# A change to a kernel

A Trainium2 kernel in raw Bass. Each change is traced through the code before it is run; then its result is given, and at the end why.

## The inputs

From the reference program:

~~~python
kernel_name = 'mk_seq_postln_d1_jaxref_r4_f0de2a'
~~~

The reference program's inputs, by name, type and shape:

~~~text
L0_attn_x: float32 [4, 1024, 256]
L0_attn_time_decay: float32 [256]
L0_attn_time_mix_k: float32 [256]
L0_attn_time_mix_v: float32 [256]
L0_attn_time_mix_r: float32 [256]
L0_attn_time_mix_g: float32 [256]
L0_attn_W_r: float32 [256, 256]
L0_attn_W_k: float32 [256, 256]
L0_attn_W_v: float32 [256, 256]
L0_attn_W_g: float32 [256, 256]
L0_attn_W_o: float32 [256, 256]
L0_attn_ln_gamma: float32 [256]
L0_attn_ln_beta: float32 [256]
L0_ffn_w_gate: float32 [704, 256]
L0_ffn_w_up: float32 [704, 256]
L0_ffn_w_down: float32 [256, 704]
~~~

## The kernel

This version passes the check below. Parts that the changes do not touch are left out, as marked.

~~~python
from contextlib import ExitStack
import concourse.bass as bass
from concourse import mybir
# ... lines 4 to 9 stand in the diff
P = 128
B, T, C = 4, 1024, 256
HEADS, D = 16, 16
HID = 704
BLK = 16
KC = C // P
TPB = T // P
MID = P // 2 - 1
NH = (HID + P - 1) // P
# ... lines 19 to 24 stand in the diff
ROUND = 1.5 * 2.0 ** 22
BELOW = 1.0 - 2.0 ** -23
R, V, G, K = range(4)
# ... lines 28 to 30 left out
FFN = 1
LAG_MAX = 7 + FFN
TAB, LN, LN2, QN = 11, 8, 4, 7
class Tile:
    def __init__(self, b, c, back=0):
        self.b, self.c, self.back = b, c, back
    def count(self, per_tile, more):
        value = self.affine(per_tile * TPB, per_tile * self.c + more)
        return min(value, per_tile * B * TPB) if isinstance(value, int) else value
    def first(self):
# ... lines 41 to 46 stand in the diff
    eng.wait_ge(sem, value)
def tile_at(b, c):
    def tile(lag):
        if isinstance(b, int):
            g = b * TPB + c - lag
            return Tile(g // TPB, g % TPB) if 0 <= g < B * TPB else None
        return Tile(b, (c - lag) % TPB, (c - lag) // TPB)
    return tile
def run_tiles(eng, step, looped, ahead=0, early=None):
    def whole(tile, c=None):
# ... lines 57 to 73 left out
def draining(tile, general):
    return not general and tile(0) is None and tile(1) is None
# ... lines 76 to 81 left out
def build(nc, x, time_decay, mix_k, mix_v, mix_r, mix_g, w_r, w_k, w_v, w_g, w_o, gamma, beta,
          w_gate, w_up, w_down, out):
    with ExitStack() as ctx:
        def sb(name, shape, dt=F32):
            return ctx.enter_context(nc.sbuf_tensor(name, shape, dt))[:]
        def sem(name):
            return ctx.enter_context(nc.semaphore(name))
        bank = [ctx.enter_context(nc.psum_tensor(f"bank{i}", [P, 512], F32))[:] for i in range(8)]
        B_T, B_PA, B_PB, B_S0, B_S1, B_O, B_GATE, B_UP = bank
        w_bank = (B_GATE, B_UP)
        s_bank = (B_PA, B_PB, B_S0, B_S1)
        ident = sb("ident", [P, P])
        block = sb("block", [P, P])
        parity = sb("parity", [P, 2])
        ones = sb("ones", [P, P])
        neg_half = sb("neg_half", [P, 1])
        minus = sb("minus", [P, 1])
        idle = sb("idle", [P, 9])
        mu = sb("mu", [P, 4, KC])
# ... lines 101 to 120 left out
        hid, h_grid, h_mag = (late[:, i * HID:(i + 1) * HID] for i in range(3))
# ... lines 122 to 137 left out
        rv = sb("rv", [P, 4, 2, KC, P])
        r_par = sb("r_par", [P, 2, KC, 2, P])
        v_tok = sb("v_tok", [P, 4, C])
# ... lines 141 to 162 stand in the diff
        rstd = sb("rstd", [P, 3])
# ... lines 164 to 169 stand in the diff
        h_inv = sb("h_inv", [P, HID // BLK])
        xq = sb("xq", [P, TPB, C])
# ... lines 172 to 174 left out
        hq_t = sb("hq_t", [P, 2, NH, P])
# ... lines 176 to 184 left out
        w_tr, w_moved = sem("w_tr"), sem("w_moved")
        q_step = [sem(f"q_step{i}") for i in range(2)]
        q_ready = sem("q_ready")
# ... lines 188 to 196 left out
        o_done, u_done, wo_done, xq_tr, gu_done = (sem("o_done"), sem("u_done"), sem("wo_done"),
# ... lines 198 to 203 stand in the diff
        tanh_ready, x1_ready, x_norm_ready = sem("tanh_ready"), sem("x1_ready"), sem("x_norm_ready")
        x_rstd, y_rstd = sem("x_rstd"), sem("y_rstd")
        x_mean, y_mean = sem("x_mean"), sem("y_mean")
        s_moved, sig_ready, xq_t_ready, h_t_ready = (sem("s_moved"), sem("sig_ready"),
                                                    sem("xq_t_ready"), sem("h_t_ready"))
        s_masked, gate_pow_ready, rstd_ready, rstd2_ready = (
            sem("s_masked"), sem("gate_pow_ready"), sem("rstd_ready"), sem("rstd2_ready"))
        xb_ready, state_ready, xq_ready, hq_ready = (sem("xb_ready"), sem("state_ready"),
                                                    sem("xq_ready"), sem("hq_ready"))
        shifted, mixed, kd_ready, attn_ready, s_added, s_half_ready = (
            sem("shifted"), sem("mixed"), sem("kd_ready"), sem("attn_ready"), sem("s_added"),
            sem("s_half_ready"))
        ln_step, xquant_step, hid_step, hquant_step, ln2_step = (
# ... lines 217 to 226 left out
        def kd_pair(slot, pair):
            a = kd[:, slot, 64 * pair:64 * pair + 64]
            return bass.AP(tensor=a.tensor, offset=a.offset,
                           ap=[list(a.ap[0]), [3 * D, 2], [1, D]])
# ... lines 231 to 284 left out
        def _(pool):
            g = nc.gpsimd
            g.memset(ones, 1.0).then_inc(const_step, 1)
# ... lines 288 to 290 left out
            g.affine_select(out=ident, in_=ones, compare_op=ALU.is_equal, fill=0.0, base=0,
                            pattern=[[-1, P]], channel_multiplier=1).then_inc(const_step, 1)
            g.affine_select(out=block, in_=ones, compare_op=ALU.is_ge, fill=0.0, base=0,
                            pattern=[[-D, P // D], [0, D]], channel_multiplier=1
                            ).then_inc(const_step, 1)
            pool.wait_ge(const_step, 5)
            g.affine_select(out=block, in_=block, compare_op=ALU.is_ge, fill=0.0, base=D - 1,
                            pattern=[[D, P // D], [0, D]], channel_multiplier=-1
                            ).then_inc(const_step, 1)
            g.memset(kd, 0.0).then_inc(zeroed, 1)
            g.memset(down_t, 0.0).then_inc(zeroed, 1)
            for i in range(2):
                g.memset(idle[:, 2 + i:3 + i], 0.0).then_inc(y_stored[i], 1)
            def rstd_of(t, i, general):
# ... lines 305 to 310 left out
                if i:
                    ready = x_norm_ready if i == 1 else rstd2_ready
                    wait(pool, (rstd_ready, x_rstd, y_rstd)[i], t.count(1, 1))
                    if general:
                        g.tensor_tensor(nmr[:, i:i + 1], mv[:, i, 0:1], rstd[:, i:i + 1], ALU.mult
                                        ).then_inc((rstd_ready, x_mean, y_mean)[i], 1)
                        wait(pool, (rstd_ready, x_mean, y_mean)[i], t.count(1, 1))
                        g.tensor_tensor(nmr[:, i:i + 1], nmr[:, i:i + 1], minus, ALU.mult
                                        ).then_inc(ready, 1)
# ... lines 320 to 331 stand in the diff
                    wait(pool, xq_tr, t.count(1, 1 - (2 if general else TPB)))
                    nb = C // BLK
                    g.tensor_tensor(blocks(xq[:, t.c], nb), blocks(x_grid, nb),
                                    per_block(x_scale, nb), ALU.mult).then_inc(xq_ready, 1)
            def step(tile, general):
                ffn = 0 if general else FFN
                t = None if general else tile(3)
# ... lines 339 to 347 stand in the diff
                    wait(pool, mixed, t.count(4, -4))
# ... lines 349 to 356 left out
                if t is not None:
                    if t.first():
                        pool.wait_ge(norm_loaded, 16 * 2)
                    wait(pool, x_in[t.c], t.affine(16, 16))
                    wait(pool, ln_step, t.count(LN, 5 - 2 * LN))
                    g.tensor_tensor(xb[:, t.c % 2], x_tok[:, t.c], beta_b, ALU.add
                                    ).then_inc(xb_ready, 1)
# ... lines 364 to 370 stand in the diff
                t = tile(6 + ffn)
                if t is not None:
                    wait(pool, hquant_step, t.count(QN, QN))
                    wait(pool, h_tr, t.count(1, -1))
                    nb = HID // BLK
                    g.tensor_tensor(blocks(hq[:, t.c % 2, 0:HID], nb), blocks(h_grid, nb),
                                    per_block(h_scale, nb), ALU.mult).then_inc(hq_ready, 1)
# ... lines 378 to 383 stand in the diff
                if not general:
# ... lines 385 to 387 left out
            def dequantize(n):
                w = pieces[n]
                rows, cols = w.shape
                a = q_grid[0:rows, n % 2, 0:cols]
                pool.wait_ge(q_step[n % 2], QN * (n // 2 + 1))
                nb = cols // BLK
                g.tensor_tensor(blocks(w, nb), blocks(a, nb),
                                per_block(q_scale[0:rows, n % 4], nb), ALU.mult).then_inc(q_ready, 1)
            def pad_hidden():
                pool.wait_ge(q_ready, len(pieces))
                g.memset(hq[:, :, HID:HPAD], 0.0).then_inc(zeroed, 1)
                pool.wait_ge(zeroed, 3)
            def early(c):
                if c == 0:
                    for n in range(len(pieces)):
                        dequantize(n)
                    pad_hidden()
            pool.wait_ge(zeroed, 2)
            def run(general):
                if general:
                    pool.wait_ge(tab_step, TAB)
                    g.memset(half_pow, 0.5).then_inc(pow_reset, 1)
                run_tiles(pool, lambda tile: step(tile, general), general,
# ... lines 411 to 414 left out
        def _(act):
# ... lines 416 to 419 left out
            s.activation(decay, edecay, ACT.Exp, scale=-1.0).then_inc(decay_done, 1)
            act.wait_ge(exceeds_ready, 2)
            s.activation(tab_decay, edecay_min, ACT.Exp, scale=-1.0).then_inc(decay_done, 1)
            def move_x(t):
                wait(act, x_tr, t.count(1, 1))
                wait(act, mixed, t.count(4, -4))
                s.copy(x_t[:, t.c % 2, :, 1:P + 1],
                       B_T[:, 0:C].rearrange("p (k n) -> p k n", k=KC)).then_inc(x_moved, 1)
                wait(act, x_moved, t.count(1, 1))
                prev = x_t[:, t.c % 2, :, 2:3] if t.c == 0 else x_t[:, (t.c + 1) % 2, :, P:P + 1]
                s.copy(x_t[:, t.c % 2, :, 0:1], prev).then_inc(x_t_ready, 1)
            move_x(Tile(0, 0))
            s.activation(idle[:, 8:9], td[:, 0:1], ACT.Silu)
            act.wait_ge(ipow_tr, 1)
            s.copy(ipow, B_O[:, 0:C]).then_inc(tabs_moved, 1)
            act.wait_ge(block_mm, 1)
            for p in range(4):
                rows = slice(32 * p, 32 * p + 32)
                s.copy(half_decay[rows], B_S0[rows, 0:C].rearrange("p (k n) -> p k n", k=KC)[:, :, rows]
                       ).then_inc(tabs_moved, 1)
            act.wait_ge(zeroed, 2)
            for i in range(5):
                act.wait_ge(w_tr, i + 1)
                s.copy(proj_t[:, i].rearrange("p k c -> p (k c)"), w_bank[i % 2]).then_inc(w_moved, 1)
# ... lines 444 to 450 left out
            def move_down(half):
                for j in range(half * NH // 2, (half + 1) * NH // 2):
                    act.wait_ge(w_tr, 13 + j + 1)
                    rows = min(P, HID - j * P)
# ... lines 455 to 463 left out
            def early(c, general):
                if general and c == 0:
# ... lines 466 to 468 left out
                    for half in range(2):
                        move_down(half)
# ... lines 471 to 477 stand in the diff
                wait(act, hid_step, t.count(2, i - 1))
                s.activation(sig_h[:, i], B_GATE[:, 0:HH], ACT.Silu).then_inc(sig_ready, 1)
            def normalised(dst, src, i, sem):
                s.activation(dst, src, ACT.Identity, bias=nmr[:, i:i + 1], scale=rstd[:, i:i + 1]
                             ).then_inc(sem, 1)
            def tanh_half(t, done):
                if t is not None:
                    wait(act, done, t.count(1, 1))
# ... lines 486 to 491 stand in the diff
                    wait(act, y_stored[t.c % 2], t.affine(16 * TPB // 2, 16 * (t.c // 2) + 1))
                    normalised(y_out[:, t.c % 2], u2, 2, y_ready)
            def step(tile, general):
                o_used, u_used = (attn_ready, attn_ready) if general else (o_done, u_done)
                ffn, x_slots = (0, 4) if general else (FFN, TPB)
# ... lines 497 to 509 left out
                if t is not None:
                    wait(act, r_v_done, t.count(1, 1))
                    wait(act, o_used, t.count(1, -3))
                    s.copy(rv[:, t.c % 4].rearrange("p a k n -> p (a k n)"), B_PA).then_inc(rv_ready, 1)
                    if not general:
                        wait(act, s_done, t.count(QUADS, -QUADS))
                        for par in range(2):
                            s.activation(r_par[:, t.c % 2, :, par],
                                         B_PA[:, 0:C].rearrange("p (k n) -> p k n", k=KC),
                                         ACT.Copy, scale=parity[:, par:par + 1]
                                         ).then_inc(r_par_ready, 1)
# ... lines 521 to 526 stand in the diff
                if t is not None:
                    score(t, 0)
                    score(t, 1)
                t = tile(5 + ffn)
# ... lines 531 to 535 left out
                    score(t, 3)
# ... lines 537 to 555 stand in the diff
                    wait(act, ln_step, t.count(LN, LN))
                    wait(act, ln2_step, t.count(LN2, 1 - x_slots * LN2))
                    wait(act, xquant_step, t.count(QN, 4 - x_slots * QN))
                    normalised(x1[:, t.c], u, 1, x1_ready)
                t = tile(5 + ffn)
                if t is not None and not drain:
                    gate(t, 1)
                if drain:
# ... lines 564 to 571 left out
        def _(pe):
# ... lines 573 to 645 left out
            def scores_of(t):
# ... lines 647 to 651 left out
                wait(pe, ln2_step, t.count(LN2, 1 - (5 + FFN) * LN2))
                wait(pe, h_t_ready, t.count(2, -8 - 2 * FFN))
                wait(pe, s_moved, t.count(QUADS, 0))
# ... lines 655 to 700 stand in the diff
                        pe.wait_ge(gu_lo_ready, 4)
                    wait(pe, xq_t_ready, t.count(1, 1))
                for b, o in ((B_GATE, 0), (B_UP, HID)):
                    if b is B_GATE:
# ... lines 705 to 710 stand in the diff
                        mm = t_.matmul(b[:, 0:HH], x[:, t.c % 2, k], w[:, k, o + i * HH:o + (i + 1) * HH],
                                       start=(n == 0), stop=(n == len(parts) - 1))
                    mm.then_inc(gate_done if b is B_GATE else gu_done, 1)
            def project_g(t):
                for m in range(KC):
                    for k in range(KC):
                        mm = t_.matmul(B_PB[:, m * P:(m + 1) * P], proj_t[:, G, k, m * P:(m + 1) * P],
                                       mix[:, t.c % 2, G, k], start=(k == 0), stop=(k == KC - 1))
                mm.then_inc(g_done, 1)
# ... lines 720 to 745 left out
            def project_g_k(t, general):
                if general:
                    project_g(t)
                    for m in range(KC):
                        for k in range(KC):
                            mm = t_.matmul(B_PB[:, C + m * P:C + (m + 1) * P],
                                           proj_t[:, K, k, m * P:(m + 1) * P],
                                           mix[:, t.c % 2, K, k], start=(k == 0), stop=(k == KC - 1))
                else:
                    wait(pe, mixed, t.count(4, 4))
                    wait(pe, tanh_ready, t.count(1, 1))
                    for k in range(KC):
                        mm = t_.matmul(B_PB[:, C:2 * C], mix[:, t.c % 2, K, k], proj_t[:, K, k],
                                       start=(k == 0), stop=(k == KC - 1))
                mm.then_inc(g_k_done, 1)
            def project_out(t, general):
                if t is not None:
                    wait(pe, attn_ready, t.count(1, 1))
                    wait(pe, ln_step, t.count(LN, 4 - LN))
                    if not general:
                        wait(pe, s_moved, t.count(QUADS, QUADS + 3))
                    for k in range(KC):
# ... lines 768 to 779 stand in the diff
                    mm.then_inc(xq_tr, 1)
            def transpose_h(t, ffn, general):
                if t is not None:
                    wait(pe, hq_ready, t.count(1, 1))
                    wait(pe, rv_ready, t.count(1, 6 + ffn))
                    if not general:
                        wait(pe, r_par_ready, t.count(2, 12 + 2 * ffn))
                        wait(pe, s_moved, t.count(QUADS, (4 + ffn) * QUADS + 2))
                    wait(pe, tanh_ready, t.count(1, 6 + ffn))
                    wait(pe, kd_ready, t.count(1, 6 + ffn))
                    wait(pe, ln2_step, t.count(LN2, 1 - LN2))
                    for j in range(NH):
                        b = B_PA if j < 4 else B_PB
                        mm = t_.transpose(b[:, (j % 4) * P:(j % 4 + 1) * P],
                                          hq[:, t.c % 2, j * P:(j + 1) * P], ident)
                    mm.then_inc(h_tr, 1)
            def project_down(t):
                if t is not None:
                    for j in range(NH):
                        if j in (0, 4):
                            wait(pe, h_t_ready, t.count(2, 1 + j // 4))
                        mm = t_.matmul(B_PA[:, 0:C], hq_t[:, t.c % 2, j], down_t[:, j],
                                       start=(j == 0), stop=(j == NH - 1))
                    mm.then_inc(down_done, 1)
            def spread_heads(t):
                for hf in range(KC):
                    with pe.Fori(0, D) as j:
                        wait(pe, rv_ready, t.count(1, 1))
                        pe.wait_ge(scan_step, t.count(SCAN * KC * D, SCAN * D * hf) + SCAN * j + 2)
                        for b, i in ((B_S0, 1), (B_S1, 0)):
                            mm = t_.matmul(b[:, 0:P], select, rv[:, t.c % 4, i, hf], start=True, stop=True)
                        mm.then_inc(spread, 1)
            def step(tile, general):
                ffn = 0 if general else FFN
                drain = draining(tile, general)
                t = tile(4)
# ... lines 816 to 822 stand in the diff
                if t is not None and not t.first():
# ... lines 824 to 826 left out
                if not general:
# ... lines 828 to 834 stand in the diff
                    project_g_k(t, general)
# ... lines 836 to 840 left out
                if t is not None:
# ... lines 842 to 849 stand in the diff
                    wait(pe, rv_ready, t.count(1, 1))
# ... lines 851 to 864 stand in the diff
                    project_down(tile(6 + ffn))
# ... lines 866 to 872 left out
        def _(dve):
# ... lines 874 to 879 left out
            def grid(k, src, dst, nb, scale, inv, mag, sem, at):
                rows = src.shape[0]
                s3, d3, m = blocks(src, nb), blocks(dst, nb), mag[0:rows, 0:nb * BLK]
                sc, iv = scale[0:rows, 0:nb], inv[0:rows, 0:nb]
                if k:
                    wait(dve, sem, at(k))
                if k == 0:
                    ins = v.tensor_reduce(sc, s3, AX.X, ALU.max, apply_absolute_value=True)
                elif k == 1:
                    ins = v.tensor_scalar(sc, sc, 1.0 / 6.0, 1e-12, ALU.mult, ALU.max)
                elif k == 2:
                    ins = v.reciprocal(iv, sc)
                elif k == 3:
                    ins = v.scalar_tensor_tensor(d3, s3, -BELOW, per_block(inv[0:rows], nb),
                                                 ALU.mult, ALU.mult)
                elif k == 4:
                    ins = v.tensor_scalar(m.bitcast(I32), dst.bitcast(I32), TWO_UP, ROUND_UP,
                                          ALU.bitwise_and, ALU.bitwise_or)
                elif k == 5:
                    ins = v.scalar_tensor_tensor(dst, m, ROUND, dst, ALU.max, ALU.add)
                else:
                    ins = v.scalar_tensor_tensor(dst, m, ROUND, dst, ALU.max, ALU.subtract)
                ins.then_inc(sem, 1)
# ... lines 903 to 977 left out
            def scan_heads(t):
# ... lines 979 to 981 left out
                for hf in range(KC):
# ... lines 983 to 985 left out
                    with dve.Fori(0, D) as j:
# ... lines 987 to 1004 left out
                        v.tensor_copy(carry, scan_state[:, P - 1:P]).then_inc(scan_step, 1)
                        dve.wait_ge(scan_step, done + SCAN * j + 6)
                        v.tensor_tensor(scan_sum[:, hf], scan_sum[:, hf], scan_out, ALU.add
                                        ).then_inc(scan_step, 1)
            def step(tile, general):
                ffn = 0 if general else FFN
# ... lines 1011 to 1016 stand in the diff
                    if i == (R if general else G):
# ... lines 1018 to 1020 left out
                    for k in range(KC):
                        ins = v.scalar_tensor_tensor(
                            mix[:, t0.c % 2, i, k], shift[:, t0.c % 2, k], mu[:, i, k:k + 1],
# ... lines 1024 to 1044 stand in the diff
                            wait(dve, wo_done, t4.count(1, 1))
                        norm(k, B_S0[:, 0:C], 0, ln_step, t4, 1)
                def norm2(k):
                    if t4 is not None:
                        if k == 0:
                            wait(dve, ln_step, t4.count(LN, 5))
                        norm(k, u, 1, ln_step, t4, 6)
                def norm3(k):
                    if t7 is not None:
                        if k == 0:
                            wait(dve, ln2_step, t7.count(LN2, 1))
                        norm(k, u2, 2, ln2_step, t7, 2)
                def gated(i):
                    if t5 is None:
                        return
                    if i == 0:
                        wait(dve, hquant_step, t5.count(QN, 0))
                    wait(dve, gu_done, t5.count(2, i + 1))
                    wait(dve, sig_ready, t5.count(2, i + 1))
                    v.tensor_tensor(hid[:, i * HH:(i + 1) * HH], sig_h[:, i], B_UP[:, 0:HH], ALU.mult
                                    ).then_inc(hid_step, 1)
# ... lines 1066 to 1109 left out
                moves = t3 is not None and t3.c != TPB - 1 and not general
                def gate_heads():
                    if t3 is not None:
                        wait(dve, o_done, t3.count(1, 1))
# ... lines 1114 to 1128 stand in the diff
                        else:
                            v.tensor_tensor(s_part, part, state[:, t3.c % 2], ALU.add
                                            ).then_inc(s_added, 1)
                    elif i == 1:
                        wait(dve, s_added, t3.affine(TPB - 1, t3.c + 1))
                        v.tensor_tensor(s_half, s_part, half_decay, ALU.mult).then_inc(s_half_ready, 1)
                    else:
                        wait(dve, s_half_ready, t3.affine(TPB - 1, t3.c + 1))
                        v.tensor_tensor(state[:, nt % 2], s_half, half_decay, ALU.mult
                                        ).then_inc(state_ready, 1)
# ... lines 1139 to 1150 left out
                if draining(tile, general):
# ... lines 1152 to 1154 left out
                    norm1(0)
                    hgrid(1)
                    norm1(1)
                    hgrid(2)
# ... lines 1159 to 1166 stand in the diff
                    norm2(0)
                    hgrid(5)
                    norm3(0)
                    norm2(1)
                    hgrid(6)
# ... lines 1172 to 1178 stand in the diff
                    next_state(1)
                    xgrid(1)
                    next_state(2)
                    for k in range(2, QN):
# ... lines 1183 to 1211 left out
                if t0 is not None and t0.b == 0 and t0.c <= 5:
# ... lines 1213 to 1222 left out
                    for k in range(3):
                        norm1(k)
                    for i in (G, R, V, K):
                        mix_of(i)
# ... lines 1227 to 1232 stand in the diff
                    gate_heads()
                    for i in range(3):
                        next_state(i)
                    if c <= 3:
                        weights(c, 3 if c else 0)
                    for k in range(QN):
# ... lines 1239 to 1277 stand in the diff
                xgrid(6)
                gated(1)
            dve.wait_ge(mu_loaded, 16 * 4)
            dve.wait_ge(zeroed, 2)
            def run(general):
                if general:
                    dve.wait_ge(w_tr, 5)
                    v.tensor_reduce(select_row, ident.rearrange("p (h j) -> p j h", j=D), AX.X,
                                    ALU.add).then_inc(select_step, 1)
# ... lines 1287 to 1315 left out
~~~

## The check

Each version is built for the chip and then run in the instruction-level simulator with its race detector on. The run must end, and the outputs must be finite and agree with the reference within bounds. A version can fail by a data race, a semaphore race, a deadlock, NaN or inf, wrong values, a read of memory that it has not written, or a refusal by the build. The simulator fills memory that was never written with NaN and refuses most reads of bytes that still belong to an earlier tile.

## Change 1, to the kernel above

~~~diff
--- before.py
+++ after.py
@@ -4,6 +4,7 @@
 F32 = mybir.dt.float32
 F32R = mybir.dt.float32r
 I32 = mybir.dt.int32
+BF16 = mybir.dt.bfloat16
 ALU = mybir.AluOpType
 ACT = mybir.ActivationFunctionType
 AX = mybir.AxisListType
@@ -19,6 +20,7 @@
 HPAD = NH * P
 HH = HID // 2
 QUADS = HEADS // 4
+SUB = P // 2
 EPS = 1e-5
 TWO_UP = 0x40800000
 ROUND_UP = 0x0B400000
@@ -41,6 +43,9 @@
         return isinstance(self.b, int) and self.b == 0 and self.c == 0
     def affine(self, per_batch, more):
         return self.b * per_batch + (more + per_batch * self.back)
+def handed_on(t, ahead):
+    g = t.b * TPB + t.c + ahead
+    return (TPB - 1) * (g // TPB) + min(g % TPB, TPB - 1)
 def wait(eng, sem, value):
     if isinstance(value, int) and value <= 0:
         return
@@ -141,22 +146,24 @@
         sig_g = sb("sig_g", [P, 2, KC, P])
         gate_pow = sb("gate_pow", [P, 4, KC, P])
         kd = sb("kd", [P, 4, HEADS * 2 * D])
-        scores = sb("scores", [P, 2, HEADS, P])
-        w_in = scores.rearrange("p a h n -> p (a h n)")[:, 0:5 * KC * C].rearrange(
-            "p (i k c) -> p i k c", i=5, k=KC)
+        wide = sb("wide", [P, 5 * KC * C])
+        w_in = wide.rearrange("p (i k c) -> p i k c", i=5, k=KC)
+        scores = wide[:, 0:2 * HEADS * SUB].rearrange("p (a h n) -> p a h n", a=2, h=HEADS)
         zeros = sb("zeros", [P, P])
         s_part = sb("s_part", [P, KC, 2 * D])
         s_half = sb("s_half", [P, KC, 2 * D])
         state = sb("state", [P, 2, KC, 2 * D])
+        state_mid = sb("state_mid", [P, 2, KC, 2 * D])
         attn = sb("attn", [P, 2, KC, P])
         u1 = sb("u1", [P, C])
         u = sb("u", [P, C])
         x1 = sb("x1", [P, TPB, C])
-        select = scores[:, 0, 7]
-        scan_sum = scores[:, 0, 0:KC]
-        scan_kv, scan_state, scan_out = (scores[:, 0, KC + i] for i in range(3))
-        scan_carry = scores[:, 0, 5, 0:KC * D]
-        select_row = scores[:, 0, 6, 0:D]
+        scan = wide[:, 0:8 * P].rearrange("p (h n) -> p h n", h=8)
+        select = scan[:, 7]
+        scan_sum = scan[:, 0:KC]
+        scan_kv, scan_state, scan_out = (scan[:, KC + i] for i in range(3))
+        scan_carry = scan[:, 5, 0:KC * D]
+        select_row = scan[:, 6, 0:D]
         stats = sb("stats", [P, 3, 6])
         mv = sb("mv", [P, 3, 2])
         veps = sb("veps", [P, 3])
@@ -164,6 +171,8 @@
         nmr = sb("nmr", [P, 3])
         x_grid = sb("x_grid", [P, C])
         x_mag = sb("x_mag", [P, C])
+        x_pow = sb("x_pow", [P, C], BF16)
+        h_pow = sb("h_pow", [P, HID], BF16)
         x_scale = sb("x_scale", [P, C // BLK])
         h_scale = sb("h_scale", [P, HID // BLK])
         x_inv = sb("x_inv", [P, C // BLK])
@@ -198,6 +207,7 @@
                                                   sem("xq_tr"), sem("gu_done"))
         h_tr, down_done = sem("h_tr"), sem("down_done")
         g_done, gate_done = sem("g_done"), sem("gate_done")
+        mid_ready = sem("mid_ready")
         x_moved, x_t_ready, rv_ready, v_tok_ready = (
             sem("x_moved"), sem("x_t_ready"), sem("rv_ready"), sem("v_tok_ready"))
         r_par_ready = sem("r_par_ready")
@@ -320,12 +330,16 @@
                     else:
                         g.tensor_scalar(nmr[:, i:i + 1], mv[:, i, 0:1], rstd[:, i:i + 1], -1.0,
                                         ALU.mult, ALU.mult).then_inc(ready, 1)
-            def mask(t, q):
-                wait(pool, s_moved, t.count(QUADS, q + 1))
-                a = scores[:, t.c % 2, 4 * q:4 * q + 4, :]
+            def mask(t, half):
+                wait(pool, s_moved, t.count(QUADS, QUADS))
+                a = scores[half * SUB:(half + 1) * SUB, t.c % 2]
                 g.affine_select(out=a, in_=a, compare_op=ALU.is_ge, fill=0.0, base=0,
-                                pattern=[[0, 4], [1, P]], channel_multiplier=-1
+                                pattern=[[0, HEADS], [1, SUB]], channel_multiplier=-1
                                 ).then_inc(s_masked, 1)
+            def block_scale(t, sc, sem):
+                if t is not None:
+                    wait(pool, sem, t.count(QN, 1))
+                    g.tensor_scalar(sc, sc, 1.0 / 6.0, 1e-12, ALU.mult, ALU.max).then_inc(sem, 1)
             def scale_x(t, general):
                 if t is not None:
                     wait(pool, xquant_step, t.count(QN, QN))
@@ -339,9 +353,12 @@
                 if t is not None:
                     wait(pool, mixed, t.count(4, 12))
                     mask(t, 0)
+                drain = draining(tile, general)
+                shared = not general and not drain
+                if shared:
+                    block_scale(tile(6 + ffn), h_scale, hquant_step)
+                if t is not None:
                     mask(t, 1)
-                    mask(t, 2)
-                    mask(t, 3)
                 t = tile(0)
                 if t is not None:
                     wait(pool, x_t_ready, t.count(1, 1))
@@ -364,7 +381,6 @@
                 t = tile(4)
                 if t is not None:
                     rstd_of(t, 0, general)
-                drain = draining(tile, general)
                 t = tile(7 + ffn)
                 if t is not None and not drain:
                     rstd_of(t, 2, general)
@@ -378,6 +394,8 @@
                 t = tile(7 + ffn)
                 if t is not None and drain:
                     rstd_of(t, 2, general)
+                if shared:
+                    block_scale(tile(5), x_scale, xquant_step)
                 t = tile(4)
                 if t is not None:
                     rstd_of(t, 1, general)
@@ -471,7 +489,7 @@
             def score(t, q):
                 wait(act, s_done, t.count(QUADS, q + 1))
                 wait(act, o_done, t.count(1, -1))
-                src = s_bank[q].rearrange("p (h n) -> p h n", h=4)
+                src = s_bank[q][:, 0:4 * SUB].rearrange("p (h n) -> p h n", h=4)
                 s.copy(scores[:, t.c % 2, 4 * q:4 * q + 4, :], src).then_inc(s_moved, 1)
             def gate(t, i):
                 wait(act, gate_done, t.count(2, i + 1))
@@ -486,6 +504,18 @@
                     wait(act, gate_pow_ready, t.count(1, -1))
                     s.activation(sig_g[:, t.c % 2], B_PB[:, 0:256].rearrange("p (k n) -> p k n", k=KC),
                                  ACT.Tanh, scale=0.5).then_inc(tanh_ready, 1)
+            def rounding_power(t, dst, src, sem):
+                if t is not None:
+                    wait(act, sem, t.count(QN, 4))
+                    s.activation(dst, src, ACT.Abs, scale=2.0 ** 22).then_inc(sem, 1)
+            def move_h(t):
+                if t is not None:
+                    wait(act, h_tr, t.count(1, 1))
+                    wait(act, down_done, t.count(1, -1))
+                    s.copy(hq_t[:, t.c % 2, 0:4], B_PA.rearrange("p (h n) -> p h n", h=4)
+                           ).then_inc(h_t_ready, 1)
+                    s.copy(hq_t[:, t.c % 2, 4:6], B_PB[:, 0:256].rearrange("p (h n) -> p h n", h=2)
+                           ).then_inc(h_t_ready, 1)
             def output(t):
                 if t is not None:
                     wait(act, rstd2_ready, t.count(1, 1))
@@ -521,6 +551,8 @@
                     if general:
                         tanh_half(t, g_k_done)
                 drain = draining(tile, general)
+                if not general and not drain:
+                    rounding_power(tile(6 + ffn), h_pow, h_grid, hquant_step)
                 if not drain:
                     output(tile(7 + ffn))
                 t = None if general else tile(2)
@@ -537,19 +569,17 @@
                 t = tile(5 + ffn)
                 if t is not None and drain:
                     gate(t, 1)
-                t = tile(6 + ffn)
-                if t is not None:
-                    wait(act, h_tr, t.count(1, 1))
-                    wait(act, down_done, t.count(1, -1))
-                    s.copy(hq_t[:, t.c % 2, 0:4], B_PA.rearrange("p (h n) -> p h n", h=4)
-                           ).then_inc(h_t_ready, 1)
-                    s.copy(hq_t[:, t.c % 2, 4:6], B_PB[:, 0:256].rearrange("p (h n) -> p h n", h=2)
-                           ).then_inc(h_t_ready, 1)
+                if general:
+                    move_h(tile(6 + ffn))
                 t = tile(1)
                 if t is not None:
                     wait(act, v_tr, t.count(1, 1))
                     wait(act, u_used, t.count(1, -3))
                     s.copy(v_tok[:, t.c % 4], B_T[:, 0:C]).then_inc(v_tok_ready, 1)
+                if not general:
+                    move_h(tile(6 + ffn))
+                if not general and not drain:
+                    rounding_power(tile(5), x_pow, x_grid, xquant_step)
                 t = tile(4)
                 if t is not None:
                     wait(act, x_norm_ready, t.count(1, 1))
@@ -655,46 +685,67 @@
                 for hf in range(KC):
                     for q in range(QUADS):
                         rows = slice(32 * q, 32 * q + 32)
-                        mm = t_.matmul(s_bank[q][:, hf * 256:hf * 256 + 256],
-                                       rv[rows, t.c % 4, 1, hf],
-                                       r_par[rows, t.c % 2, hf].rearrange("p r n -> p (r n)"),
-                                       start=True, stop=True, skip_group_check=True)
+                        for half in range(2):
+                            part = slice(half * SUB, (half + 1) * SUB)
+                            mm = t_.matmul(s_bank[q][part, hf * P:(hf + 1) * P],
+                                           rv[rows, t.c % 4, 1, hf, part],
+                                           r_par[rows, t.c % 2, hf, :, part],
+                                           start=True, stop=True, skip_group_check=True)
                         if hf == KC - 1:
                             mm.then_inc(s_done, 1)
             def sums_of(t):
                 wait(pe, kd_ready, t.count(1, 1))
                 wait(pe, v_tok_ready, t.count(1, 1))
-                wait(pe, attn_ready, t.count(1, 0))
                 wait(pe, s_added, t.affine(TPB - 1, t.c))
-                for hf in range(KC):
-                    for p in range(4):
-                        rows = slice(32 * p, 32 * p + 32)
-                        mm = t_.matmul(B_O[rows, 256 + 32 * hf:256 + 32 * hf + 32],
-                                       v_tok[:, t.c % 4, hf * P + 32 * p:hf * P + 32 * p + 32],
-                                       kd_pair(t.c % 4, 4 * hf + p),
-                                       start=True, stop=True, skip_group_check=True)
-                mm.then_inc(u_done, 1)
-                if t.c:
-                    wait(pe, state_ready, t.affine(TPB - 1, t.c))
+                wait(pe, mid_ready, t.count(2, 0))
+                wait(pe, xq_t_ready, t.count(1, 1 - (2 + FFN)))
+                wait(pe, v_tok_ready, t.count(1, 2))
+                wait(pe, x_moved, t.count(1, 4))
+                for rows_in, col in ((slice(0, P), 256), (slice(0, SUB), 256 + 4 * D)):
                     for hf in range(KC):
                         for p in range(4):
                             rows = slice(32 * p, 32 * p + 32)
-                            t_.matmul(B_O[rows, hf * P:(hf + 1) * P], state[rows, t.c % 2, hf],
-                                      rv[rows, t.c % 4, 0, hf], start=(hf == 0), stop=False,
-                                      skip_group_check=True)
+                            mm = t_.matmul(B_T[rows, col + 32 * hf:col + 32 * hf + 32],
+                                           v_tok[rows_in, t.c % 4, hf * P + 32 * p:hf * P + 32 * p + 32],
+                                           kd_pair(t.c % 4, 4 * hf + p)[rows_in],
+                                           start=True, stop=True, skip_group_check=True)
+                mm.then_inc(u_done, 1)
             def outs_of(t):
-                wait(pe, s_masked, t.count(QUADS, QUADS))
+                wait(pe, attn_ready, t.count(1, 0))
+                wait(pe, hid_step, t.count(2, -2 * (2 + FFN)))
+                wait(pe, s_masked, t.count(2, 2))
+                if t.b == 0 and t.c <= 3:
+                    pe.wait_ge(w_moved, (7, 11, 16, 13 + NH)[t.c])
+                out_of = (B_O, B_UP)
                 for i in range(4):
                     hf, par = i // 2, i % 2
                     for q in range(QUADS):
                         row = 32 * q
                         h = 8 * hf + 2 * q + par
-                        mm = t_.matmul(B_O[row:row + 32, hf * P:(hf + 1) * P],
-                                       kd[:, t.c % 4, 32 * h:32 * h + 32], scores[:, t.c % 2, 4 * q + i],
-                                       start=(t.c == 0 and i == 0), stop=(par == 1),
-                                       skip_group_check=True)
+                        for half in range(2):
+                            part = slice(half * SUB, (half + 1) * SUB)
+                            mm = t_.matmul(out_of[half][row:row + 32, hf * SUB:(hf + 1) * SUB],
+                                           kd[part, t.c % 4, 32 * h:32 * h + 32],
+                                           scores[part, t.c % 2, 4 * q + i],
+                                           start=(i == 0), stop=(par == 1 and half == 0 and t.c == 0),
+                                           skip_group_check=True)
+                before = (state, state_mid)
+                if t.c:
+                    wait(pe, state_ready, t.affine(TPB - 1, t.c))
+                wait(pe, mid_ready, t.count(2, 2))
+                for half in range(2):
+                    if half == 0 and t.c == 0:
+                        continue
+                    part = slice(half * SUB, (half + 1) * SUB)
+                    for hf in range(KC):
+                        for p in range(4):
+                            rows = slice(32 * p, 32 * p + 32)
+                            mm = t_.matmul(out_of[half][rows, hf * SUB:(hf + 1) * SUB],
+                                           before[half][rows, t.c % 2, hf],
+                                           rv[rows, t.c % 4, 0, hf, part], start=False, stop=True,
+                                           skip_group_check=True)
                 mm.then_inc(o_done, 1)
-            def gate_up(t, i):
+            def gate_up(t, i, general):
                 if i == 0:
                     if t.first():
                         pe.wait_ge(w_moved, 13 + NH)
@@ -705,6 +756,8 @@
                         wait(pe, sig_ready, t.count(2, i))
                     else:
                         wait(pe, hid_step, t.count(2, i))
+                        if not general and i == 0:
+                            wait(pe, attn_ready, t.count(1, 3 + FFN))
                     parts = [(x, w, k) for x, w in ((xq_hi, gu_hi), (xq_hi, gu_lo), (xq_lo, gu_hi))
                              for k in range(KC)]
                     for n, (x, w, k) in enumerate(parts):
@@ -768,12 +821,15 @@
                         mm = t_.matmul(B_S0[:, 0:C], attn[:, t.c % 2, k], proj_t[:, 4, k],
                                        start=(k == 0), stop=(k == KC - 1))
                     mm.then_inc(wo_done, 1)
-            def transpose_xq(t, ffn):
+            def transpose_xq(t, ffn, general):
                 if t is not None:
                     wait(pe, xq_ready, t.count(1, 1))
                     wait(pe, v_tok_ready, t.count(1, 4 + ffn))
                     wait(pe, xq_t_ready, t.count(1, 0))
                     wait(pe, x_moved, t.count(1, 6 + ffn))
+                    if not general:
+                        wait(pe, mid_ready, t.count(2, 6))
+                        wait(pe, s_added, min(handed_on(t, 3), B * (TPB - 1)))
                     for k in range(KC):
                         mm = t_.transpose(B_T[:, k * P:(k + 1) * P],
                                           xq[:, t.c, k * P:(k + 1) * P], ident)
@@ -816,7 +872,7 @@
                 if t is not None and general:
                     spread_heads(t)
                 if drain:
-                    transpose_xq(tile(5 + ffn), ffn)
+                    transpose_xq(tile(5 + ffn), ffn, general)
                     if tile(2) is None:
                         project_down(tile(7 + ffn))
                 t = tile(0)
@@ -828,7 +884,7 @@
                     project_g_first(tile(1))
                     turn(tile, 0)
                 if not drain:
-                    transpose_xq(tile(5 + ffn), ffn)
+                    transpose_xq(tile(5 + ffn), ffn, general)
                 t = tile(1)
                 if t is not None:
                     project_r_v(t, general)
@@ -842,8 +898,8 @@
                     scores_of(t)
                 t = tile(5 + ffn)
                 if t is not None:
-                    gate_up(t, 0)
-                if not drain:
+                    gate_up(t, 0, general)
+                if general:
                     transpose_h(tile(6 + ffn), ffn, general)
                 t = tile(1)
                 if t is not None:
@@ -851,14 +907,19 @@
                     wait(pe, x_moved, t.count(1, 2))
                     wait(pe, xq_t_ready, t.count(1, -3 - ffn))
                     wait(pe, v_tok_ready, t.count(1, 0))
+                    if not general:
+                        wait(pe, mid_ready, t.count(2, -2))
+                        wait(pe, s_added, handed_on(t, -1))
                     for k in range(KC):
                         mm = t_.transpose(B_T[:, k * P:(k + 1) * P], rv[:, t.c % 4, 1, k], ident)
                     mm.then_inc(v_tr, 1)
                 if not general:
                     project_out(tile(3), general)
+                    if not drain:
+                        transpose_h(tile(6 + ffn), ffn, general)
                 t = tile(5 + ffn)
                 if t is not None:
-                    gate_up(t, 1)
+                    gate_up(t, 1, general)
                 if drain:
                     transpose_h(tile(6 + ffn), ffn, general)
                 else:
@@ -1011,6 +1072,7 @@
                 t0, t1, t2, t3, t4 = (tile(lag) for lag in range(5))
                 t5, t6, t7 = (tile(lag + ffn) for lag in (5, 6, 7))
                 tx = t4 if general else tile(5)
+                shared = not general and not draining(tile, general)
                 def mix_of(i):
                     if t0 is None:
                         return
@@ -1024,21 +1086,21 @@
                             x_t[:, t0.c % 2, k, 1:P + 1], ALU.mult, ALU.add)
                     ins.then_inc(mixed, 1)
                 def xgrid(k):
-                    if tx is None:
+                    if tx is None or shared and k in (1, 4):
                         return
                     if k == 0:
                         wait(dve, x1_ready, tx.count(1, 1))
                         wait(dve, xq_ready, tx.count(1, 0))
-                    grid(k, x1[:, tx.c], x_grid, C // BLK, x_scale, x_inv, x_mag, xquant_step,
-                         lambda i: tx.count(QN, i))
+                    grid(k, x1[:, tx.c], x_grid, C // BLK, x_scale, x_inv, x_pow if shared else x_mag,
+                         xquant_step, lambda i: tx.count(QN, i))
                 def hgrid(k):
-                    if t6 is None:
+                    if t6 is None or shared and k in (1, 4):
                         return
                     if k == 0:
                         wait(dve, hid_step, t6.count(2, 2))
                         wait(dve, hq_ready, t6.count(1, 0))
-                    grid(k, hid, h_grid, HID // BLK, h_scale, h_inv, h_mag, hquant_step,
-                         lambda i: t6.count(QN, i))
+                    grid(k, hid, h_grid, HID // BLK, h_scale, h_inv, h_pow if shared else h_mag,
+                         hquant_step, lambda i: t6.count(QN, i))
                 def norm1(k):
                     if t4 is not None:
                         if k == 0:
@@ -1114,15 +1176,37 @@
                         wait(dve, u_done, t3.count(1, 1))
                         wait(dve, gate_pow_ready, t3.count(1, 1))
                         wait(dve, wo_done, t3.count(1, -1))
-                        v.tensor_tensor(attn[:, t3.c % 2],
-                                        B_O[:, 0:256].rearrange("p (k n) -> p k n", k=KC),
-                                        gate_pow[:, t3.c % 4], ALU.mult).then_inc(attn_ready, 1)
+                        for half, b in enumerate((B_O, B_UP)):
+                            part = slice(half * SUB, (half + 1) * SUB)
+                            ins = v.tensor_tensor(attn[:, t3.c % 2, :, part],
+                                                  b[:, 0:KC * SUB].rearrange("p (k n) -> p k n", k=KC),
+                                                  gate_pow[:, t3.c % 4, :, part], ALU.mult)
+                        ins.then_inc(attn_ready, 1)
+                def middle_state():
+                    if t3 is None:
+                        return
+                    wait(dve, u_done, t3.count(1, 1))
+                    wait(dve, o_done, t3.count(1, -1))
+                    if t3.c:
+                        wait(dve, state_ready, t3.affine(TPB - 1, t3.c))
+                    half = B_T[:, 256 + 4 * D:256 + 8 * D].rearrange("p (k b n) -> p k b n", k=KC, b=2)
+                    mid = state_mid[:, t3.c % 2].rearrange("p k (b n) -> p k b n", b=2)
+                    whole = state[:, t3.c % 2].rearrange("p k (b n) -> p k b n", b=2)
+                    for par in range(2):
+                        if t3.c == 0:
+                            v.tensor_scalar(mid[:, :, par], half[:, :, par], parity[:, par:par + 1],
+                                            None, ALU.mult).then_inc(mid_ready, 1)
+                        else:
+                            v.scalar_tensor_tensor(mid[:, :, par], half[:, :, par],
+                                                   parity[:, par:par + 1], whole[:, :, par],
+                                                   ALU.mult, ALU.add).then_inc(mid_ready, 1)
                 def next_state(i):
                     if not moves:
                         return
                     nt = t3.c + 1
                     if i == 0:
-                        part = B_O[:, 256:256 + 4 * D].rearrange("p (k n) -> p k n", k=KC)
+                        part = B_T[:, 256:256 + 4 * D].rearrange("p (k n) -> p k n", k=KC)
+                        wait(dve, u_done, t3.count(1, 1))
                         wait(dve, state_ready, t3.affine(TPB - 1, t3.c))
                         if t3.c == 0:
                             v.tensor_copy(s_part, part).then_inc(s_added, 1)
@@ -1159,8 +1243,10 @@
                     norm1(2)
                     centred()
                     low_x()
+                    middle_state()
                     hgrid(3)
                     residual()
+                    gate_heads()
                     hgrid(4)
                     if t2 is None:
                         add_x1()
@@ -1172,7 +1258,6 @@
                     norm3(1)
                     norm2(2)
                     norm3(2)
-                    gate_heads()
                     next_state(0)
                     gated(0)
                     xgrid(0)
@@ -1227,6 +1312,7 @@
                     centred()
                     residual()
                     keys()
+                    middle_state()
                     gate_power()
                     for k in range(3):
                         norm2(k)
@@ -1239,39 +1325,36 @@
                         xgrid(k)
                     return
                 hgrid(0)
-                hgrid(1)
                 add_x1()
+                norm1(0)
+                norm3(0)
                 hgrid(2)
-                norm3(0)
-                norm1(0)
+                norm1(1)
                 norm3(1)
-                norm1(1)
+                norm1(2)
                 norm3(2)
-                norm1(2)
                 low_x()
                 centred()
                 hgrid(3)
                 residual()
-                hgrid(4)
                 keys()
+                middle_state()
                 norm2(0)
+                hgrid(5)
+                gate_heads()
+                hgrid(6)
+                norm2(1)
+                next_state(0)
+                norm2(2)
+                xgrid(0)
+                gated(0)
                 gate_power()
-                hgrid(5)
-                norm2(1)
-                hgrid(6)
-                norm2(2)
-                gate_heads()
-                next_state(0)
-                xgrid(0)
-                xgrid(1)
-                gated(0)
                 xgrid(2)
                 next_state(1)
                 mix_of(G)
                 xgrid(3)
                 next_state(2)
                 mix_of(R)
-                xgrid(4)
                 mix_of(V)
                 xgrid(5)
                 mix_of(K)
~~~

### Trace

1. Hunks in order.
- Adds `BF16`, `SUB = 64` and `handed_on`.
- `scores` becomes `[P,2,16,64]` inside `wide`, shared with `w_in` and `scan`. New buffers are `state_mid`, `x_pow`, `h_pow`; new semaphore `mid_ready`.
- Pool: `mask` works per partition half, so `s_masked` gains 2 a tile. `block_scale` takes grid step 1.
- ACT: `score` copies 256 columns, `rounding_power` takes grid step 4, `move_h` moves after the `v_tok` copy.
- PE: `scores_of` covers the diagonal halves. `sums_of` writes `B_T[:, 256:384]`. `outs_of` writes `B_O` and `B_UP`. `gate_up`, `transpose_xq` and the v transpose gain waits. `transpose_h` moves after `project_out`.
- DVE: the grids skip k = 1, 4 when `shared`. `gate_heads` reads two banks, `middle_state` is new, `next_state` reads `B_T`, and the step is reordered.

2. Space and aliases. `wide` has 2560 words, against 4096 before; the additions are 512 + 512 + 1408 bytes, so the total shrinks. `scores` uses 2048 words and `scan` 1024, both inside `wide`.

3. Does `rounding_power` round as step 4 did? The old constant is 1.5·2^22, 1.5·2^23 or 1.5·2^24 for |x| < 2, < 4, ≥ 4, giving steps 0.5, 1, 2. The new one is max(bf16(|x|·2^22), `ROUND`), which lies in the same binades. At the edges, 3.995 gives 2^24 and rounds to 4; −2.004 gives 2^23 and rounds to −2. The constant is a multiple of 2^15, so ties keep their parity. The grid is the same.

4. Grid semaphores, tile n, base 7n. DVE k0 gives +1. Pool waits `count(QN, 1)` and gives +2. DVE k2 and k3 give +4. ACT waits `count(QN, 4)` and gives +5. DVE k5 waits 5. Each increment waits on the one before it, so one increment meets each wait. Can `h_pow` be overwritten under the previous k6? k0 waits `hq_ready` `count(1, 0)`, which Pool raises after `count(QN, QN)`. `x_pow` closes through `xq_ready` likewise. All three engines form the condition from `draining(tile, general)`.

5. Score layout. Bank q receives `[part, hf*128 + par*64 + n]`, read as h = 2·hf + par, which is `i` in `scores[part, slot, 4*q + i]`. Both halves write columns 0–255 on their own 64 partitions, so the copy reads only written bytes. `mask` on partitions 64–127 with `base=0` needs a channel index counted from the first partition of the operand; the Trainium skill does not say which origin applies.

6. Accumulation in `outs_of`. The Trainium skill, "PSUM — Partial Sum Buffer", states that a first matmul clears the written-bits of the bank on the quadrants it writes, and that later matmuls add where a bit is set and overwrite where it is clear. In each bank and quadrant q: i = 0 starts columns 0–63, i = 1 adds, i = 2 overwrites columns 64–127, i = 3 adds, and the state matmuls add. At `t.c == 0` half 0 has no state term, and half 1 uses `state_mid` alone.

7. Row tiles. The same page warns of two writes from different row tiles of one tiling mode into one bank and quadrant. Rows 0–63 go to `B_O` and rows 64–127 to `B_UP`. The 32-row state matmuls each write their own quadrant. The 64-row and 32-row matmuls meet in one quadrant but differ in tiling mode, a case the page does not cover; a small risk stays.

8. `state_mid`. Second-half queries need the state plus the first-half sum. `half` is columns 320–383, written by the `slice(0, SUB)` pass on all four quadrants. `parity[:, par]` keeps each head's own 16-column block, as it does for `r_par`. The write waits `o_done` `count(1, -1)`, the last reader of that slot. PE reads after `mid_ready` `count(2, 2)`. `next_state(2)` overwrites `state[:, nt % 2]` after `gate_heads` has waited `o_done`, which followed the earlier `mid_ready`.

9. Bank `B_T`, step g = 10, with tile 7 in `sums_of`.
- `transpose_xq(4)` waits `mid_ready` ≥ 14 and `s_added` ≥ `handed_on(4,3)` = 7, both through tile 6.
- `sums_of(7)` waits `xq_t_ready` ≥ 5 (tile 4), `v_tok_ready` ≥ 9 (tile 8) and `x_moved` ≥ 11 (tile 10), so earlier readers are finished.
- The v transpose of tile 9 waits `mid_ready` ≥ 16 and `s_added` ≥ `handed_on(9,-1)` = 7; tile 7 hands nothing on.
- At g = 11 these are 18 and 7 + 1 = 8.
- In the drain `count` and `min(..., 28)` cap the values.

`xq_t_ready` ≥ g−5 needs `sums_of` to be issued after `transpose_xq`. The call site and the x transpose are left out.

10. Bank `B_UP`. `outs_of(g−3)` waits `hid_step` ≥ 2g−12, both `gated` reads of tile g−7. `gate_up(g−6, 0)` waits `attn_ready` ≥ g−2, the read by `gate_heads` of tile g−3. During start-up `B_UP` is also `w_bank[1]`. `outs_of` waits `w_moved` ≥ 7, 11, 16, 19, the last equal to the `13 + NH` of `gate_up`. `project_out(tile(3))` waits `attn_ready` `count(1, 1)` before the rest of the step. The body of `turn`, which decides whether 7, 11 and 16 are exact, is left out.

11. Removed waits. `attn_ready` `count(1, 0)` leaves `sums_of` and reappears in `outs_of`, now the only writer of `B_O`. `next_state(0)` gains its own `u_done` wait. `move_h` keeps both of its waits.

12. A cycle in the steady step?
- Pool `block_scale(h)` needs `hgrid(0)`, the first on DVE, whose inputs come from the previous step.
- `hgrid(5)` needs ACT's rounding, which needs `hgrid(3)`, earlier on DVE.
- `middle_state` needs `u_done`, and `outs_of` needs `mid_ready`; both precede `gate_heads`, which precedes the `B_UP` part of `gate_up(0)` and `gated(0)`.
- `xgrid(2)` needs Pool's second `block_scale`, queued behind `hq`, which needs `hgrid(6)`, already passed.
- `xgrid(5)` needs ACT past `move_h`, so `h_tr`, so `project_out`, `hq_ready` and `kd_ready` ≥ g; all arise before `xgrid(5)`.
- `scores_of(g−2)` waits `h_t_ready` ≥ 2g−14, the previous step's `move_h`.

No cycle shows. `gate_power` now follows `gate_heads`; its tile index is left out.

13. Drain and start-up. In the drain `low_x` precedes `middle_state`, and `gate_heads` needs only `outs_of`, which precedes `gate_up`. At c = 5 `xgrid(0)` follows `norm2`, then Pool's `block_scale` and ACT's rounding follow as in step 4.

14. Operands. `middle_state` and `gate_heads` each take one PSUM input. Pool touches only SBUF. The bf16 writes go to SBUF. `attn_ready` rides on the second of two DVE instructions; the PSUM page states that the VectorE queue is strict FIFO.

15. Weighing. No printed line gives a fault. The riskiest new access is `outs_of` writing `B_UP` while it still serves as a weight bank, closed by `pe.wait_ge(w_moved, (7, 11, 16, 13 + NH)[t.c])` and by the `attn_ready` wait in `project_out`. Behind it stand the mixed tiling modes of step 7 and the mask origin of step 5. The forecast is a pass, with a data race on a PSUM bank as the likeliest alternative.

Verdict before the run: it passes the check (chance of passing: 64 in 100).

### Result

The version failed with a data race.

~~~text
RaceCondition: Serialization hazard (Pool instruction with Q7 core 4 reading SBUF partitions 64-79 then Pool instruction with Q7 core 0 reading SBUF partitions 64-79): the earlier instruction is Pool instruction #23 and engine Pool is only synchronized with Pool instructions through #21 when the current instruction issues; two Q7 cores both reading, or both writing, the same 16 SBUF partitions at the same time can corrupt data and hang the Pool engine (seen on trn2 hardware). Make the Pool engine wait for the earlier instruction's completion before it issues the current one.
Earlier instruction:
I-232 :  PL TensorTensor wait:S[q_step1]>=14 out=[dt.float32@late_set+1536:[[3168, 128], [1, 768]]] in=[dt.float32@hq_set+768:[[1536, 128], [1, 768]], dt.float32@q_scale_set+144:[[192, 128], [1, 48], [0, 16]]] op=AluOpType.mult  update:S[q_ready]++1
Current instruction:
I-237 :  PL TensorScalarAffineSelect wait:S[s_moved]>=4 out=[dt.float32@wide_set+163840:[[2560, 64], [1, 1024]]] in=[R[Pool_zero], dt.float32@wide_set+163840:[[2560, 64], [1, 1024]]] base=0 pattern=[[0, 16], [1, 64]] channel_multiplier=-1 compare_op=AluOpType.is_ge fill_value=nan  update:S[s_masked]++1
~~~

## Trying a fix

The message sets Pool #23, a `dequantize` multiply over 128 partitions, against the first `mask(t, 1)`. The select's offset 163840 is 64 rows of 2560, so it covers partitions 64-127. Q7 cores count from the operand's start: core 0 takes 64-79 there, while core 4 took them in #23. `s_moved` >= 4 orders ACT's copies, and Pool is known complete only through #21. The change's `a = scores[half * SUB:(half + 1) * SUB, t.c % 2]` set this off; every later full-height Pool instruction meets the same shift. A repair must keep each partition on one core. Starting both selects at partition 0 does that everywhere, where waits would be needed before and after each upper mask. No other printed Pool operand starts above 0.

~~~diff
--- before.py
+++ after.py
@@ -333,6 +333,8 @@
             def mask(t, half):
                 wait(pool, s_moved, t.count(QUADS, QUADS))
-                a = scores[half * SUB:(half + 1) * SUB, t.c % 2]
-                g.affine_select(out=a, in_=a, compare_op=ALU.is_ge, fill=0.0, base=0,
+                if half:
+                    wait(pool, s_masked, t.count(2, 1))
+                a = scores[0:(half + 1) * SUB, t.c % 2]
+                g.affine_select(out=a, in_=a, compare_op=ALU.is_ge, fill=0.0, base=half * SUB,
                                 pattern=[[0, HEADS], [1, SUB]], channel_multiplier=-1
                                 ).then_inc(s_masked, 1)
~~~

The second select spans 128 partitions: `SUB - p + n` is positive for p < 64, leaving the first half as masked, and equals n - (p - 64) above. Both operands start at 0, so the cores keep their partitions. The new wait asks `s_masked` for 2n + 1 at tile n, which `mask(t, 0)` supplies; the total stays two a tile and no space is added. The remaining risk is a hidden fault: `outs_of` mixes 64-row and 32-row tiles in a bank, and the `w_moved` counts rest on left-out lines. Chance of passing: 66 in 100.

The patched version passed the check.

The pass covers both edits together, the common start at partition 0 and the new `s_masked` wait. By reading, the common start keeps each partition on one core in every printed Pool instruction. The patched version was not run on a chip. Two statements go too far. "A repair must keep each partition on one core": waits on Pool's own completions would also cure it. "every later full-height Pool instruction meets the same shift": one issued after a wait that covers the mask does not. Neither edit was tested alone. The wait stands before the upper mask only, so with the old start at partition 64 it would not order a later full-height Pool instruction after that mask.

## Why change 1 failed

Two Q7 cores must not both read, or both write, the same 16 partitions at once, in whatever tensors: the rule is the message's. The Trainium skill, "GPSIMD Engine Reference", agrees that consecutive Pool instructions are no barrier between cores. The old `mask` spanned all 128 partitions, so each core kept its own.

On trn2 such a meeting has been seen to corrupt data and hang the engine, as the message says; whether the two cores meet depends on timing.

The trace in hindsight. Step 5 stood on the faulty line and asked only about the index: "`mask` on partitions 64–127 with `base=0` needs a channel index counted from the first partition". Step 14 then closed the engine with "Pool touches only SBUF". Neither asked whether Pool instructions on different tensors need a wait between them when their start partitions differ. Step 15's "No printed line gives a fault" was therefore false, since the line in `mask` was printed, and the data race it named as the likeliest alternative was on a PSUM bank, not between two Pool instructions in SBUF. Two smaller statements go too far and have no part in this failure. Step 11 calls `outs_of` "now the only writer of `B_O`", but `s.copy(ipow, B_O[:, 0:C])` reads what a start-up write, not printed, put there. Step 13 says that `gate_heads` "needs only `outs_of`", but it also waits on `u_done`, `gate_pow_ready` and `wo_done`.

The printed code showed the gap: `mask` itself waits only on `s_moved`, which ACT raises, while its Pool neighbours, `block_scale` on `h_scale` and the `xb` add, span 128 partitions. The printed call of `dequantize`, in `early`, is followed by `pad_hidden`, which waits for every `q_ready`, so I-232 must come from a call that is left out. The same clash with `block_scale` is likely in steady steps (not run).

The numbers of steps 2, 3, 4, 9, 10 and 12 recount correctly. The risks of steps 7 and 10 stand unchanged in the patched version; the simulator accepted them, which settles nothing about the chip. The index origin at partition 64 was not run to a result, and selects that start at partition 0 remove the question.

To carry over. When a change makes two Pool instructions start at different partitions, check whether different Q7 cores would both read, or both write, the same 16 SBUF partitions, in any tensors. If so, the later instruction, whichever of the two it is, must be ordered after the completion of the earlier one; a wait on another engine's semaphore does not by itself show that.
